# A change to a kernel

A Trainium2 kernel in raw Bass. Each change is traced through the code before it is run; then its result is given, and at the end why.

## The inputs

The reference program's inputs, by name, type and shape:

~~~text
x: float32 [8, 512, 256]
ctx_1024: float32 [8, 64, 256]
condB_tau: float32 [8]
fside_BxS2_0: float32 [8, 64]
condB_pt: float32 [8]
_lenS2: int32 [8]
L0_xcond_Wq: float32 [256, 256]
L0_xcond_bq: float32 [256]
L0_xcond_Wk: float32 [256, 256]
L0_xcond_bk: float32 [256]
L0_xcond_Wv: float32 [256, 256]
L0_xcond_bv: float32 [256]
L0_xcond_Wo: float32 [256, 256]
L0_xcond_bo: float32 [256]
L0_ffn_gate_w: float32 [256, 8]
L0_ffn_w1: float32 [8, 256, 512]
L0_ffn_b1: float32 [8, 512]
L0_ffn_ln1_g: float32 [8, 512]
L0_ffn_ln1_b: float32 [8, 512]
L0_ffn_w2: float32 [8, 512, 256]
L0_ffn_b2: float32 [8, 256]
L0_ffn_ln_g: float32 [256]
L0_ffn_ln_b: float32 [256]
L1_xcond_Wq: float32 [256, 256]
L1_xcond_bq: float32 [256]
L1_xcond_Wk: float32 [256, 256]
L1_xcond_bk: float32 [256]
L1_xcond_Wv: float32 [256, 256]
L1_xcond_bv: float32 [256]
L1_xcond_Wo: float32 [256, 256]
L1_xcond_bo: float32 [256]
L1_ffn_W1: float32 [256, 1024]
L1_ffn_b1: float32 [1024]
L1_ffn_quantum_phases: float32 [1024]
L1_ffn_quantum_weights_real: float32 [1024]
L1_ffn_quantum_weights_imag: float32 [1024]
L1_ffn_W2: float32 [1024, 256]
L1_ffn_b2: float32 [256]
L2_xcond_W_a: float32 [256, 256]
L2_xcond_W_c: float32 [256, 512]
L2_ffn_router_w: float32 [8, 256]
L2_ffn_w1: float32 [8, 1024, 256]
L2_ffn_b1: float32 [8, 1024]
L2_ffn_w2: float32 [8, 256, 1024]
L2_ffn_b2: float32 [8, 256]
L3_xcond_Wq: float32 [256, 256]
L3_xcond_bq: float32 [256]
L3_xcond_Wk: float32 [256, 256]
L3_xcond_bk: float32 [256]
L3_xcond_Wv: float32 [256, 256]
L3_xcond_bv: float32 [256]
L3_xcond_Wo: float32 [256, 256]
L3_xcond_bo: float32 [256]
L3_ffn_w_gate: float32 [1024, 256]
L3_ffn_w_up: float32 [1024, 256]
L3_ffn_w_down: float32 [256, 1024]
~~~

## The kernel

This version passes the check below. Parts that the changes do not touch are left out, as marked.

~~~python
from contextlib import ExitStack
import numpy as np
import concourse.bass as bass
from concourse import mybir
F32 = mybir.dt.float32
BF16 = mybir.dt.bfloat16
I32 = mybir.dt.int32
U32 = mybir.dt.uint32
ALU = mybir.AluOpType
ACT = mybir.ActivationFunctionType
AX = mybir.AxisListType
P = 128
NB, SEQ, D = 8, 512, 256
TPB = SEQ // P
NT = NB * TPB
DC = D // P
# ... lines 17 to 28 left out
MAGIC = 1.5 * 2.0 ** 23
# ... lines 30 to 78 left out
class Core:
    def __init__(self, nc, ctx, a):
# ... lines 81 to 92 left out
        self.mean = sb("mean", [P, NT])
        self.rstd = sb("rstd", [P, NT])
# ... lines 95 to 111 left out
    def xt(self, n):
        return self.x[:, bass.ds(n * D, D)]
# ... lines 114 to 171 left out
class Norm:
# ... lines 173 to 177 left out
    def statistics(self, dve, n, at=None):
        at = self.k.xt(n) if at is None else at
        dve.bn_stats(self.k.stats[:, bass.ds(n, 1), :], at).then_inc(self.taken, 1)
    def moments(self, dve, b):
# ... lines 182 to 185 left out
        mean = k.mean[:, tiles]
        dve.wait_ge(self.taken, (b + 1) * TPB)
        dve.tensor_tensor(d, me, mo, ALU.subtract).then_inc(ch, 1)
        dve.tensor_tensor(m2, ve, vo, ALU.add).then_inc(ch, 1)
        dve.tensor_tensor(mean, me, mo, ALU.add).then_inc(ch, 1)
        dve.wait_ge(ch, 5 * b + 3)
        dve.scalar_tensor_tensor(v, d, 0.25, d, ALU.mult, ALU.mult).then_inc(ch, 1)
        dve.tensor_scalar(mean, mean, 0.5 if self.shift is None else -0.5, None, ALU.mult)
# ... lines 194 to 196 left out
    def root(self, pool, b):
        k, tiles = self.k, bass.ds(b * TPB, TPB)
        pool.wait_ge(self.var, b + 1)
        pool.tensor_tensor(k.rstd[:, tiles], k.lnt[:, 2, tiles], k.half[:, tiles], ALU.pow).then_inc(self.done, 1)
        if self.shift is not None:
            pool.wait_ge(self.done, b + 1)
            pool.tensor_tensor(self.shift[:, tiles], k.mean[:, tiles], k.rstd[:, tiles], ALU.mult).then_inc(self.centred, 1)
class Arrival:
# ... lines 205 to 219 left out
    def add(self, dve, b):
        k = self.k
        for n in range(b * TPB, (b + 1) * TPB):
            self.landed(dve, n)
            for j, added in enumerate((self.part, self.whole)):
                dve.scalar_tensor_tensor(k.xt(n), self.rows(j, n), k.wt[j][:, n:n + 1], k.xt(n),
# ... lines 226 to 231 left out
    def add_first(self, pool, n):
        k = self.k
        pool.wait_ge(self.scaled, n - 2 * TPB + 1)
        pool.tensor_tensor(k.xt(n), k.xt(n), self.rows(0, n), ALU.add).then_inc(self.part, 1)
    def add_second(self, dve, n):
# ... lines 237 to 239 left out
        dve.scalar_tensor_tensor(k.xt(n), self.rows(1, n), k.wt[1][:, n:n + 1], k.xt(n),
# ... lines 241 to 254 left out
def attention(nc, k, L):
# ... lines 256 to 260 left out
    with ctx:
# ... lines 262 to 277 left out
        sc_b = [ps(f"{nm}sc{c}", [P, W]) for c in range(2)]
# ... lines 279 to 284 left out
        z_done, xb_done = sem(nm + "z_done"), sem(nm + "xb_done")
# ... lines 286 to 304 left out
        with nc.Block() as block:
# ... lines 306 to 318 left out
            def _(pool):
# ... lines 320 to 326 left out
                def add_bias(b):
                    pool.wait_ge(z_done, b + 1)
# ... lines 329 to 361 left out
            def _(pe):
                def turn(b, c):
                    if c == 0:
                        pe.wait_ge(z_done, b + 1)
# ... lines 366 to 477 left out
            def _(act):
                def normalise(b):
                    act.wait_ge(centred, b + 1)
                    wait_pos(act, filled, FILLS * (b - 1) + ZT + 1)
                    for t in range(TPB):
                        n = b * TPB + t
                        o = act.activation(z[:, t, :], k.xt(n), ACT.Identity, bias=shift[:, n:n + 1],
                                           scale=k.rstd[:, n:n + 1])
                    o.then_inc(z_done, 1)
# ... lines 487 to 500 left out
                def step(b, s):
                    more = b + 1 < NB
                    for t in range(TPB):
# ... lines 504 to 529 left out
                        if t == 3 and b + 2 < NB:
                            normalise(b + 2)
# ... lines 532 to 536 left out
                normalise(0)
# ... lines 538 to 541 left out
                else:
                    normalise(1)
# ... lines 544 to 549 left out
                if normed:
                    for j in range(TOPK):
                        normed.scale(act, j, 2)
                    normalise(1)
# ... lines 554 to 557 left out
            def _(dve):
                def centre():
                    dve.scalar_tensor_tensor(shift[:, :], k.mean[:, :], -1.0, k.rstd[:, :],
# ... lines 561 to 584 left out
                def softmax(n, t):
# ... lines 586 to 589 left out
                    for g in range(GROUPS):
                        dve.wait_ge(s_max, 2 * n + g + 1)
                        dve.tensor_tensor(pr[t % 2][:, g * W:(g + 1) * W].rearrange("p (h l) -> p h l", h=HPC), wide[g],
                                          mx[g][:, :, None].to_broadcast([P, HPC, S]),
                                          ALU.subtract).then_inc(s_sub, 1)
# ... lines 595 to 598 left out
                def residual(n):
                    dve.wait_ge(y_ps, n + 1)
                    dve.tensor_tensor(k.xt(n), out_b[:, 0:D], k.xt(n), ALU.add).then_inc(x_added, 1)
                    dve.wait_ge(x_added, n + 1)
                    out_norm.statistics(dve, n)
                def split_delta():
# ... lines 605 to 610 left out
                    then(3, dve.tensor_tensor(rest[:, :], rest[:, :], part[0][:, :], ALU.subtract))
                    then(4, dve.tensor_copy(part[1][:, :], rest[:, :]))
                    then(5, dve.tensor_tensor(rest[:, :], rest[:, :], part[1][:, :], ALU.subtract))
# ... lines 614 to 693 left out
def dispatch(nc, k, L):
# ... lines 695 to 698 left out
    with ctx:
# ... lines 700 to 739 left out
        (w_in, centred, z_done, zT_ps, zT_copied, lg_ps, lg_read, v, chosen_done, place_ps, gap_done, gap_exp,
         hot_done, slot_done, hi_done, lo_done, ids_ps) = (
            sem(nm + c) for c in ("w_in", "centred", "z_done", "zT_ps", "zT_copied", "lg_ps", "lg_read", "v",
                                  "chosen", "place_ps", "gap", "gap_exp", "hot", "slot", "hi", "lo", "ids_ps"))
        with nc.Block() as block:
            @block.sync
            def _(sp):
# ... lines 747 to 749 left out
                for b in range(NB):
                    sp.wait_ge(z_done, b + 1)
# ... lines 752 to 760 left out
            def _(pe):
                def turn(b, s):
                    pe.wait_ge(z_done, b + 1)
# ... lines 764 to 801 left out
            def _(act):
                def normalise(b):
                    wait_pos(act, zT_ps, b - Z + 1)
                    if b >= Z:
                        act.wait_ge(stored[b % Z], 16 * (b // Z))
                    for t in range(TPB):
                        n = b * TPB + t
                        o = act.activation(z[b % Z][:, t * D:(t + 1) * D], k.xt(n), ACT.Identity,
                                           bias=shift[:, n:n + 1], scale=k.rstd[:, n:n + 1])
                    o.then_inc(z_done, 1)
# ... lines 812 to 816 left out
                normalise(0)
                normalise(1)
                for b in range(NB):
                    copy(b, b % 2)
                    if b + 2 < NB:
                        normalise(b + 2)
# ... lines 823 to 830 left out
            def _(pool):
                if L == 0:
                    pool.wait_ge(post_in, 16)
                    for b in range(NB):
                        pool.wait_ge(z_done, b + 1)
# ... lines 836 to 843 left out
            def _(dve):
# ... lines 845 to 867 left out
                then(dve.scalar_tensor_tensor(shift[:, :], k.mean[:, :], -1.0, k.rstd[:, :], ALU.mult, ALU.mult))
# ... lines 869 to 883 left out
                then(dve.tensor_tensor(total[:, :, :], src[:, :, :], chosen[:, :, :], ALU.subtract))
                dve.sem_inc(chosen_done, 1)
                dve.tensor_tensor(gap[:, :], top[1][:, :], top[0][:, :], ALU.subtract).then_inc(gap_done, 1)
# ... lines 887 to 900 left out
                then(dve.tensor_scalar(turn_of[:, :], turn_of[:, :], MAGIC, None, ALU.add))
                then(dve.tensor_scalar(turn_of[:, :], turn_of[:, :], MAGIC, None, ALU.subtract))
                then(dve.scalar_tensor_tensor(slot16[:, :], turn_of[:, :], -float(P), rank[:, :], ALU.mult, ALU.add))
                then(dve.tensor_scalar(tiles[:, :], tiles[:, :], P - 1.0, 1.0 / P, ALU.add, ALU.mult))
                then(dve.tensor_scalar(tiles[:, :], tiles[:, :], -(0.5 - 0.5 / P), MAGIC, ALU.add, ALU.add))
                then(dve.tensor_scalar(tiles[:, :], tiles[:, :], MAGIC, None, ALU.subtract))
# ... lines 907 to 913 left out
                then(dve.tensor_tensor(start[:, :], end[:, :], tiles[:, :], ALU.subtract))
# ... lines 915 to 955 left out
def experts(nc, k, L):
# ... lines 957 to 963 left out
    with ctx:
# ... lines 965 to 981 left out
        y_b = ps(nm + "py", [P, 512])
# ... lines 983 to 990 left out
        with nc.Block() as block:
# ... lines 992 to 1057 left out
            def _(dve):
# ... lines 1059 to 1072 left out
                def centre(j, s):
                    dve.wait_ge(rsq, j + 1)
                    dve.tensor_scalar(h[s][:, :], h[s][:, :], mv[s][:, 0:1], rs[s][:, :],
                                      ALU.subtract, ALU.mult).then_inc(h_ready, 1)
# ... lines 1077 to 1238 left out
class NormedArrival:
# ... lines 1240 to 1290 left out
    def normalise_sum(self, act, b):
        act.wait_ge(self.u_norm.centred, b + 1)
        for t in range(TPB):
            n, at = b * TPB + t, self.u[b % 2][:, t, :]
            o = act.activation(at, at, ACT.Identity, bias=self.u_shift[:, n:n + 1], scale=self.k.rstd[:, n:n + 1])
# ... lines 1296 to 1347 left out
def quantum_ffn(nc, k):
# ... lines 1349 to 1353 left out
    with ctx:
# ... lines 1355 to 1365 left out
        w_in, v, sc = k.f1_in, sem(nm + "v"), sem(nm + "sc")
        z_done, b_done, zT_ps, zT_copied, h_ps, u_done, near_done, frac, sine, mixed, q_done, y_ps, x_added = (
            sem(nm + n) for n in ("z", "b", "zT_ps", "zT_copied", "h_ps", "u", "near", "frac", "sine",
                                  "mixed", "q", "y_ps", "x"))
        with nc.Block() as block:
# ... lines 1371 to 1374 left out
            def _(pool):
                pool.wait_ge(w_in, 64)
                def bias(b):
                    pool.wait_ge(z_done, b + 1)
# ... lines 1379 to 1386 left out
            def _(dve):
# ... lines 1388 to 1402 left out
                then(dve.tensor_scalar(kt, th, 1.0 / TWO_PI, MAGIC, ALU.mult, ALU.add))
                then(dve.tensor_scalar(kt, kt, MAGIC, None, ALU.subtract))
# ... lines 1405 to 1410 left out
                for j in range(2):
                    then(dve.tensor_scalar(half_t[:, j, :], turn_t[:, j, :], MAGIC, None, ALU.add))
                    then(dve.tensor_scalar(half_t[:, j, :], half_t[:, j, :], MAGIC, None, ALU.subtract))
                    then(dve.tensor_tensor(half_t[:, j, :], turn_t[:, j, :], half_t[:, j, :], ALU.subtract))
                dve.wait_ge(sc, 1)
# ... lines 1416 to 1421 left out
                def normalise(b, s, t):
                    m = b * TPB + t
                    if t == 0:
                        wait_pos(dve, zT_ps, b - 1)
                    o = dve.tensor_scalar(z[s][:, t, :], k.xt(m), k.mean[:, bass.ds(m, 1)],
                                          k.rstd[:, bass.ds(m, 1)], ALU.subtract, ALU.mult)
                    if t == TPB - 1:
                        o.then_inc(z_done, 1)
                def fraction(m, f):
                    r = f % HS
                    dve.wait_ge(u_done, m + 1)
                    dve.tensor_scalar(near[f % 2][:, :], u[r][:, :], MAGIC, MAGIC, ALU.add,
                                      ALU.subtract).then_inc(near_done, 1)
                    dve.wait_ge(near_done, m + 1)
                    dve.tensor_tensor(u[r][:, :], u[r][:, :], near[f % 2][:, :], ALU.subtract).then_inc(frac, 1)
# ... lines 1437 to 1451 left out
                def residual(b, t):
                    m = b * TPB + t
                    dve.wait_ge(y_ps, m + 1)
                    dve.tensor_tensor(k.xt(m), yb[t % 2][:, 0:D], k.xt(m), ALU.add).then_inc(x_added, 1)
# ... lines 1456 to 1459 left out
                def step(b, s, after):
                    dve.wait_ge(b_done, b + 1)
                    def between(f):
                        if f < TPB and after(2):
                            normalise(b + 2, s, f)
# ... lines 1465 to 1468 left out
                    if after(1):
# ... lines 1470 to 1475 left out
                for b in range(2):
                    for t in range(TPB):
                        normalise(b, b, t)
# ... lines 1479 to 1481 left out
            def _(act):
                act.wait_ge(v, F1_CHAIN - 5)
                act.activation(cs[:, :, :], half_t[:, :, :], ACT.Sin, scale=TWO_PI).then_inc(sc, 1)
# ... lines 1485 to 1506 left out
                def step(b, s, after):
                    if after(1):
                        hidden(b + 1, lambda f: copy(b + 2, s) if f == 6 and after(2) else None)
                over_batches_ahead(act, step)
            @block.tensor
            def _(pe):
                pe.wait_ge(w_in, 64)
                def turn(b, s):
                    pe.wait_ge(z_done, b + 1)
# ... lines 1516 to 1544 left out
                def step(b, s, after):
                    if after(1):
                        pe.wait_ge(zT_copied, b + 2)
                    for f in range(FC):
                        if after(1):
                            hidden(b + 1, 1 - s, f)
                        second(b, s, f)
                        if f == 5 and after(2):
# ... lines 1553 to 1555 left out
def window_attention(nc, k):
# ... lines 1557 to 1559 left out
    with ctx:
# ... lines 1561 to 1579 left out
        (z_done, zT_ps, zT_copied, c_ps, c_read, s_ps, s_read, s_masked, s_max, s_sub, e_done, s_sum, s_rec,
# ... lines 1581 to 1584 left out
        with nc.Block() as block:
# ... lines 1586 to 1594 left out
            def _(dve):
# ... lines 1596 to 1604 left out
                then(dve.tensor_scalar(lo[:, :], pt[:, :], WINDOW, 0.0, ALU.subtract, ALU.max))
# ... lines 1606 to 1609 left out
                then(dve.tensor_scalar(neg[:, :, :], keep[:, :, :], 1.0, 1e9, ALU.subtract, ALU.mult))
                then(dve.tensor_scalar(dist[:, :], pt[:, :], k.cst[:, C_P:C_P + 1], None, ALU.subtract))
                then(dve.tensor_tensor(dist[:, :], dist[:, :], dist[:, :], ALU.mult))
                dve.wait_ge(ga, 1)
                def normalise(b, s):
                    wait_pos(dve, zT_ps, b - 1)
                    for t in range(TPB):
                        m = b * TPB + t
                        o = dve.tensor_scalar(z[s][:, t, :], k.xt(m), k.mean[:, bass.ds(m, 1)],
                                              k.rstd[:, bass.ds(m, 1)], ALU.subtract, ALU.mult)
                    o.then_inc(z_done, 1)
# ... lines 1621 to 1625 left out
                def softmax(b, s, between):
# ... lines 1627 to 1637 left out
                    dve.tensor_tensor(p, p, bt(mx), ALU.subtract).then_inc(s_sub, 1)
# ... lines 1639 to 1654 left out
                def step(b, s, after):
                    softmax(b, s, lambda: None if is_first(b) else residual(b - 1, 1 - s))
                    if after(1):
                        prepare(b + 1, 1 - s)
                    if after(2):
                        normalise(b + 2, s)
                    if not is_first(b):
                        statistics(b - 1)
                normalise(0, 0)
                normalise(1, 1)
# ... lines 1665 to 1673 left out
            def _(act):
# ... lines 1675 to 1680 left out
                def step(b, s, after):
                    act.wait_ge(s_sub, b + 1)
                    act.activation(pr[s][:, :, :], pr[s][:, :, :], ACT.Exp).then_inc(e_done, 1)
                    if after(1):
# ... lines 1685 to 1696 left out
            def _(pe):
                pe.wait_ge(w_in, 64)
                def turn(b, s):
                    pe.wait_ge(z_done, b + 1)
# ... lines 1701 to 1708 left out
                    for c in range(DC):
                        for kk in range(DC):
                            pe.matmul(cb[:, c * S:(c + 1) * S], wa[:, kk, c * P:(c + 1) * P], cx[s][:, kk, 0, :],
                                      start=(kk == 0), stop=(kk == DC - 1))
                    for kk in range(DC):
                        mm = pe.matmul(cb[:, D:2 * D], cx[s][:, kk, :, :].rearrange("p j l -> p (j l)"), wc[:, kk, :],
                                       start=(kk == 0), stop=(kk == DC - 1))
                    mm.then_inc(c_ps, 1)
                def scores(b, s):
                    pe.wait_ge(zT_copied, b + 1)
                    pe.wait_ge(c_read, b + 1)
                    wait_pos(pe, s_read, b)
                    for t in range(TPB):
                        for kk in range(DC):
                            mm = pe.matmul(sbk[:, t * S:(t + 1) * S], zT[s][:, kk, t * P:(t + 1) * P], ac[s][:, kk, :],
                                           start=(kk == 0), stop=(kk == DC - 1))
                    mm.then_inc(s_ps, 1)
                def step(b, s, after):
                    if after(1):
                        turn(b + 1, 1 - s)
                        prepare(b + 1, 1 - s)
                    pe.wait_ge(p_done, b + 1)
                    for g in range(TPB // 2):
                        mm = pe.transpose(tb[:, g * P:(g + 1) * P],
                                          pr[s][:, 2 * g:2 * g + 2, :].rearrange("p t l -> p (t l)"), k.ident)
                    mm.then_inc(t_ps, 1)
                    if after(1):
                        scores(b + 1, 1 - s)
                    pe.wait_ge(t_copied, b + 1)
                    for t in range(TPB):
                        m = b * TPB + t
                        wait_pos(pe, t_done, m - 1)
                        for kk in range(DC):
                            pe.matmul(yb[t % 2][:, 0:D], zT[s][:, kk, t * P:(t + 1) * P], wc[:, DC + kk, :],
                                      start=(kk == 0), stop=False)
                        half = slice(t % 2 * S, (t % 2 + 1) * S)
                        pe.matmul(yb[t % 2][:, 0:D], pT[half, t // 2 * P:(t // 2 + 1) * P], cc[s][half, :],
                                  start=False, stop=True).then_inc(y_ps, 1)
                turn(0, 0)
                prepare(0, 0)
                scores(0, 0)
                over_batches_ahead(pe, step)
def ternary_ffn(nc, k, out):
    ctx, sb, ps, sem = scoped(k)
    nm = "f3_"
    a = k.a
    FC = F3 // P
    with ctx:
        z = [sb(f"{nm}z{s}", [P, TPB, D]) for s in range(2)]
        xT = [sb(f"{nm}xT{s}", [P, DC, SEQ], BF16) for s in range(2)]
        am, zd, sc = (sb(nm + n, [P, TPB]) for n in ("am", "zd", "sc"))
        sg = [sb(f"{nm}sg{s}", [P, TPB]) for s in range(2)]
        su = [sb(f"{nm}su{s}", [P, TPB]) for s in range(2)]
        g_ = [sb(f"{nm}g{s}", [P, F3]) for s in range(2)]
        h = [sb(f"{nm}h{s}", [P, F3]) for s in range(2)]
        hm, hd, hs = ([sb(f"{nm}{n}{s}", [P, 1]) for s in range(2)] for n in ("hm", "hd", "hs"))
        hw = sb(nm + "hw", [P, TPB])
        h_gain = sem(nm + "h_gain")
        hT = [sb(f"{nm}hT{s}", [P, FC, P], BF16) for s in range(2)]
        up, down = sb(nm + "up", [P, 1]), sb(nm + "down", [P, 1])
        wq = {c: sb(nm + "wq" + c, [P, 2 * F3], BF16) for c in "gud"}
        wsum, wmean, wscale = (sb(nm + n, [P, 3]) for n in ("wsum", "wmean", "wscale"))
        xb = ps(nm + "xb", [P, SEQ])
        gb, ub = ps(nm + "gb", [P, F3]), ps(nm + "ub", [P, F3])
        hb = ps(nm + "hb", [P, FC, P])
        yb = ps(nm + "yb", [P, 512])
        w_in, v, tot_ps, magic_set = k.f3_in, sem(nm + "v"), sem(nm + "tot"), sem(nm + "magic")
        w_clip, w_done = sem(nm + "w_clip"), sem(nm + "w_done")
        z_done, z_max, z_clip, z_scale, z_gain, z_round, x_ps, x_copied = (
            sem(nm + n) for n in ("z", "z_max", "z_clip", "z_scale", "z_gain", "z_round", "x_ps", "x_copied"))
        g_ps, u_ps, g_done, h_done, h_max, h_clip, h_scale, h_round, h_tp, h_copied, y_ps, x_added = (
            sem(nm + n) for n in ("g_ps", "u_ps", "g_done", "h", "h_max", "h_clip", "h_scale", "h_round",
                                  "h_tp", "h_copied", "y_ps", "x"))
        stored = sem(nm + "stored")
        wg = wq["g"][:, :].rearrange("p (c f) -> p c f", c=DC)
        wu = wq["u"][:, :].rearrange("p (c f) -> p c f", c=DC)
        wd = wq["d"][:, :].rearrange("p (c f) -> p c f", c=FC)
        raw = k.f3_raw
        with nc.Block() as block:
            @block.gpsimd
# ... lines 1789 to 1794 stand in the diff
                def then(op):
                    n[0] += 1
                    op.then_inc(v, 1)
                    dve.wait_ge(v, n[0])
                def normalise(b, s, tiles):
                    wait_pos(dve, x_ps, DC * b - DC)
                    for t in tiles:
                        m = b * TPB + t
                        dve.tensor_scalar(z[s][:, t, :], k.xt(m), k.mean[:, bass.ds(m, 1)], k.rstd[:, bass.ds(m, 1)],
                                          ALU.subtract, ALU.mult).then_inc(z_done, 1)
                def scales(b, s):
                    dve.wait_ge(z_done, TPB * (b + 1))
                    wait_pos(dve, z_round, TPB * b)
                    dve.tensor_reduce(am[:, :], z[s][:, :, :], AX.X, ALU.max, apply_absolute_value=True).then_inc(z_max, 1)
                    dve.wait_ge(z_max, b + 1)
                    dve.tensor_scalar(zd[:, :], am[:, :], 1e-5, 1.0 / 127.0, ALU.max, ALU.mult).then_inc(z_clip, 1)
                    dve.wait_ge(z_clip, b + 1)
                    dve.reciprocal(sc[:, :], zd[:, :]).then_inc(z_scale, 1)
                def gains(s):
                    dve.tensor_scalar(sg[s][:, :], zd[:, :], wmean[:, 0:1], None, ALU.mult).then_inc(z_gain, 1)
                    dve.tensor_scalar(su[s][:, :], zd[:, :], wmean[:, 1:2], None, ALU.mult)
                def product(m, t, s):
                    dve.wait_ge(g_done, m + 1)
                    dve.wait_ge(u_ps, m + 1)
                    dve.scalar_tensor_tensor(h[t % 2][:, :], ub[:, :], su[s][:, t:t + 1], g_[t % 2][:, :],
                                             ALU.mult, ALU.mult).then_inc(h_done, 1)
                def hidden_scale(m, t):
                    u = t % 2
                    dve.wait_ge(h_done, m + 1)
                    dve.tensor_reduce(hm[u][:, :], h[u][:, :], AX.X, ALU.max, apply_absolute_value=True).then_inc(h_max, 1)
                    dve.wait_ge(h_max, m + 1)
                    dve.tensor_scalar(hd[u][:, :], hm[u][:, :], 1e-5, 1.0 / 127.0, ALU.max, ALU.mult).then_inc(h_clip, 1)
                    dve.wait_ge(h_clip, m + 1)
                    dve.reciprocal(hs[u][:, :], hd[u][:, :]).then_inc(h_scale, 1)
                    dve.tensor_scalar(hw[:, t:t + 1], hd[u][:, :], wmean[:, 2:3], None, ALU.mult).then_inc(h_gain, 1)
                def residual(m, t):
                    dve.wait_ge(y_ps, m + 1)
                    dve.wait_ge(h_gain, m + 1)
                    dve.scalar_tensor_tensor(k.xt(m), yb[:, 0:D], hw[:, t:t + 1], k.xt(m),
                                             ALU.mult, ALU.add).then_inc(x_added, 1)
                def step(b, s, after):
                    for t in range(TPB):
                        m = b * TPB + t
                        if t < TPB - 1:
                            product(m + 1, t + 1, s)
                        elif after(1):
                            product(m + 1, 0, 1 - s)
                        if t < TPB - 1 or after(1):
# ... lines 1843 to 1850 stand in the diff
                dve.wait_ge(w_in, 48)
                for j in range(3):
                    dve.tensor_reduce(wsum[:, j:j + 1], raw[j][:, :], AX.X, ALU.add,
                                      apply_absolute_value=True).then_inc(v, 1)
                n[0] = 3
                normalise(0, 0, range(TPB))
                scales(0, 0)
                dve.wait_ge(tot_ps, 1)
                then(dve.tensor_scalar(wmean[:, :], yb[:, 0:3], 1.0 / (D * F3), 1e-5, ALU.mult, ALU.max))
                then(dve.reciprocal(wscale[:, :], wmean[:, :]))
                gains(0)
                for j in range(3):
                    then(dve.tensor_scalar(raw[j][:, :], raw[j][:, :], wscale[:, j:j + 1], 1.0, ALU.mult, ALU.min))
                    dve.tensor_scalar(raw[j][:, :], raw[j][:, :], -1.0, MAGIC, ALU.max, ALU.add).then_inc(w_clip, 1)
                normalise(1, 1, range(TPB))
                scales(1, 1)
                gains(1)
                product(0, 0, 0)
                hidden_scale(0, 0)
                over_batches_ahead(dve, step)
                residual(NT - 1, TPB - 1)
            @block.scalar
            def _(act):
                def round_z(b, s, tiles):
                    act.wait_ge(z_scale, b + 1)
                    for t in tiles:
                        act.activation(z[s][:, t, :], z[s][:, t, :], ACT.Identity, bias=up[:, :],
                                       scale=sc[:, t:t + 1]).then_inc(z_round, 1)
                def copy(b, s, c):
                    act.wait_ge(x_ps, DC * b + c + 1)
                    act.activation(xT[s][:, c, :], xb[:, :], ACT.Identity, bias=down[:, :]).then_inc(x_copied, 1)
                def silu(m, t, s):
                    act.wait_ge(g_ps, m + 1)
                    act.activation(g_[t % 2][:, :], gb[:, :], ACT.Silu, scale=sg[s][:, t:t + 1]).then_inc(g_done, 1)
                def round_h(m, t):
                    act.wait_ge(h_scale, m + 1)
                    act.activation(h[t % 2][:, :], h[t % 2][:, :], ACT.Identity, bias=up[:, :],
                                   scale=hs[t % 2][:, :]).then_inc(h_round, 1)
                def copy_h(m, t):
                    act.wait_ge(h_tp, m + 1)
                    act.activation(hT[t % 2][:, :, :], hb[:, :, :], ACT.Identity, bias=down[:, :]).then_inc(h_copied, 1)
                def step(b, s, after):
                    for t in range(TPB):
                        m = b * TPB + t
                        round_h(m, t)
                        if t == 1 and after(1):
                            copy(b + 1, 1 - s, 0)
                        if t < TPB - 2:
                            silu(m + 2, t + 2, s)
                        elif after(1):
                            act.wait_ge(z_gain, b + 2)
                            silu(m + 2, t + 2 - TPB, 1 - s)
# ... lines 1903 to 1912 stand in the diff
                    copy(0, 0, c)
                for j, c in enumerate("gud"):
                    act.wait_ge(w_clip, j + 1)
                    act.activation(wq[c][:, :], raw[j][:, :], ACT.Identity, bias=down[:, :]).then_inc(w_done, 1)
                    if j == 1:
# ... lines 1918 to 1924 stand in the diff
                def turn(b, s, c):
                    pe.wait_ge(z_round, TPB * (b + 1))
                    wait_pos(pe, x_copied, DC * b + c)
                    for t in range(TPB):
                        mm = pe.transpose(xb[:, t * P:(t + 1) * P], z[s][:, t, c * P:(c + 1) * P], k.ident)
                    mm.then_inc(x_ps, 1)
                def layer(dst, w, t, s):
                    for j in range(F3 // 512):
                        for c in range(DC):
                            mm = pe.matmul(dst[:, j * 512:(j + 1) * 512], xT[s][:, c, t * P:(t + 1) * P],
                                           w[:, c, j * 512:(j + 1) * 512], start=(c == 0), stop=(c == DC - 1))
                    return mm
                def gate(m, t, s):
                    wait_pos(pe, g_done, m)
                    layer(gb, wg, t, s).then_inc(g_ps, 1)
                def lift(m, t, s):
                    wait_pos(pe, h_done, m)
                    layer(ub, wu, t, s).then_inc(u_ps, 1)
                def turn_h(m, t):
                    pe.wait_ge(h_round, m + 1)
                    wait_pos(pe, h_copied, m)
                    for f in range(FC):
                        mm = pe.transpose(hb[:, f, :], h[t % 2][:, f * P:(f + 1) * P], k.ident)
                    mm.then_inc(h_tp, 1)
                def second(m, t):
                    pe.wait_ge(h_copied, m + 1)
                    wait_pos(pe, x_added, m)
                    for f in range(FC):
                        mm = pe.matmul(yb[:, 0:D], hT[t % 2][:, f, :], wd[:, f, :], start=(f == 0), stop=(f == FC - 1))
                    mm.then_inc(y_ps, 1)
                def step(b, s, after):
                    for t in range(TPB):
                        m = b * TPB + t
                        ahead = (m + 2, t + 2, s) if t < TPB - 2 else (m + 2, t + 2 - TPB, 1 - s)
                        more = t < TPB - 2 or after(1)
                        if t == TPB - 2 and after(1):
                            pe.wait_ge(x_copied, DC * b + 2 * DC)
                        if more:
                            gate(*ahead)
                        turn_h(m, t)
                        if t == 1 and after(1):
                            turn(b + 1, 1 - s, 1)
                        if more:
                            lift(*ahead)
                        second(m, t)
                        if t == 0 and after(1):
                            turn(b + 1, 1 - s, 0)
                pe.wait_ge(v, 3)
                pe.matmul(yb[:, 0:3], k.cst[:, C_ONE:C_ONE + P], wsum[:, :], start=True, stop=True).then_inc(tot_ps, 1)
                for c in range(DC):
                    turn(0, 0, c)
                pe.wait_ge(x_copied, DC)
                pe.wait_ge(w_done, 1)
                gate(0, 0, 0)
                pe.wait_ge(w_done, 2)
                lift(0, 0, 0)
                gate(1, 1, 0)
                pe.wait_ge(w_done, 3)
                lift(1, 1, 0)
                over_batches_ahead(pe, step)
            @block.sync
            def _(sp):
                def step(b, s, first, last):
                    sp.wait_ge(x_added, b * TPB + TPB)
                    xs = k.x[:, bass.ds(b * (TPB * D), TPB * D)].rearrange("p (t d) -> p t d", t=TPB)
                    sp.dma_start(out[bass.ds(b, 1)].rearrange("b (t p) d -> p (b t) d", p=P), xs).then_inc(stored, 16)
                over_batches(sp, step)
                sp.wait_ge(stored, 16 * NB)
def load_early(nc, k, load):
    with nc.Block() as block:
        @block.sync
        def _(sp):
            load(sp, k)
def store_stage(nc, k, out):
    ctx, sb, ps, sem = scoped(k)
    with ctx:
        stored = sem("stored")
        with nc.Block() as block:
            @block.sync
            def _(sp):
# ... lines 2005 to 2009 left out
def build(nc, a, out, stages="a0 m0 a1 f1 w2 m2 a3 f3"):
    nothing = lambda sp: None
    with ExitStack() as ctx:
# ... lines 2013 to 2019 left out
        def run(st, ahead=nothing):
# ... lines 2021 to 2025 left out
            elif st[0] == "m":
                after = [L for L in layers if L > int(st[1])]
                k.next_att = after[0] if after and layers[0] <= int(st[1]) else None
# ... lines 2029 to 2135 left out
~~~

## The check

Each version is built for the chip and then run in the instruction-level simulator with its race detector on. The run must end, and the outputs must be finite and agree with the reference within bounds. A version can fail by a data race, a semaphore race, a deadlock, NaN or inf, wrong values, a read of memory that it has not written, or a refusal by the build. The simulator fills memory that was never written with NaN and refuses most reads of bytes that still belong to an earlier tile. The race detector takes semaphore waits and drains, with what follows from them, as order. Queue order serves between TensorE's matmuls and transposes, except in the row-tile case below; on another engine it does not order a compute instruction's write after an earlier compute instruction's read, whatever the distance. It also counts as data races, when nothing orders them, two engines on one PSUM bank and 32-partition quadrant, reads included; two matmuls from different row tiles of one tiling mode into one bank and quadrant; and two Pool instructions in which different Q7 cores both read or both write the same 16 partitions, the cores being counted from each operand's start partition. A wait on an engine's compute instruction covers its earlier compute instructions. Most reads of SBUF or PSUM bytes last written under another tensor's name are refused, padding included.

## Change 1, to the kernel above

~~~diff
--- before.py
+++ after.py
@@ -1789,6 +1789,20 @@
             def _(pool):
                 pool.memset(up[:, :], MAGIC).then_inc(magic_set, 1)
                 pool.memset(down[:, :], -MAGIC).then_inc(magic_set, 1)
+                def normalise(b, s):
+                    pool.wait_ge(x_ps, DC * (b - 1))
+                    for t in range(TPB):
+                        m = b * TPB + t
+                        pool.tensor_scalar(z[s][:, t, :], k.xt(m), k.mean[:, m:m + 1], k.rstd[:, m:m + 1],
+                                           ALU.subtract, ALU.mult).then_inc(z_done, 1)
+                def round_z(b, s):
+                    pool.wait_ge(z_scale, b + 1)
+                    for t in range(TPB):
+                        pool.tensor_scalar(z[s][:, t, :], z[s][:, t, :], sc[:, t:t + 1], MAGIC,
+                                           ALU.mult, ALU.add).then_inc(z_round, 1)
+                for b in range(2, NB):
+                    normalise(b, b % 2)
+                    round_z(b, b % 2)
             @block.vector
             def _(dve):
                 n = [0]
@@ -1843,8 +1857,6 @@
                             hidden_scale(m + 1, (t + 1) % TPB)
                         if not (is_first(b) and t == 0):
                             residual(m - 1, (t - 1) % TPB)
-                        if t < 2 and after(2):
-                            normalise(b + 2, s, (2 * t, 2 * t + 1))
                         if t == 2 and after(2):
                             scales(b + 2, s)
                             gains(s)
@@ -1903,10 +1915,6 @@
                         if t == 1 and after(1):
                             copy(b + 1, 1 - s, 1)
                         copy_h(m, t)
-                        if t == 0 and after(1):
-                            round_z(b + 1, 1 - s, (2, 3))
-                        if t == TPB - 1 and after(2):
-                            round_z(b + 2, s, (0, 1))
                 act.wait_ge(magic_set, 2)
                 round_z(0, 0, range(TPB))
                 for c in range(DC):
@@ -1918,7 +1926,7 @@
                         act.wait_ge(z_gain, 1)
                         silu(0, 0, 0)
                 silu(1, 1, 0)
-                round_z(1, 1, (0, 1))
+                round_z(1, 1, range(TPB))
                 over_batches_ahead(act, step)
             @block.tensor
             def _(pe):
~~~

### Trace

1. The hunks, in order.
   - Hunk 1 adds Pool functions `normalise(b, s)` and `round_z(b, s)` and a loop for b = 2..7. They touch `z[s]`, `k.xt`, `k.mean`, `k.rstd`, `sc`, and the semaphores `x_ps`, `z_done`, `z_scale`, `z_round`.
   - Hunk 2 removes the Vector `normalise(b + 2, s, ...)` calls at t = 0 and 1, with their wait on `x_ps`.
   - Hunk 3 removes the ScalarE `round_z` calls in `step`, with their waits on `z_scale`.
   - Hunk 4 makes the ScalarE prologue round all four tiles of batch 1.

2. Operand legality. The Pool operands are `z`, `x`, `mean`, `rstd` and `sc`, all from `sb`, so no PSUM is touched. The Trainium skill's GPSIMD Engine Reference bars only PSUM operands here. Shapes are [P, 256] with [P, 1] scalars, and MAGIC is an immediate. Every source has an earlier writer: `x`, `mean` and `rstd` from previous stages, and `sc` from `scales`. No tensor is added, so space is unchanged.

3. Numbers. ScalarE formed z*sc + MAGIC with a fused multiply-add. Pool does `ALU.mult, ALU.add`, which may round once more before the integer rounding. Only near ties can differ. `copy` still subtracts MAGIC through `down`. This is a small effect.

4. Counts of `z_round`. ScalarE adds 4 for batch 0 and 4 for batch 1, giving 8. Pool adds 4 for each of batches 2..7, ending at 32. `turn(b, s, c)` waits for `TPB * (b + 1)`: 8 for b = 1, 12 for b = 2, 32 for b = 7. Can Pool's first increments mix with ScalarE's? Pool's `round_z(2)` waits for `z_scale` 3, which comes from `scales(2)`, and that first does `wait_pos(dve, z_round, TPB * b)`, that is 8. The two producers are therefore ordered on this semaphore.

5. Reuse of `sc` and `zd`. `scales(b)` overwrites `sc` after `z_round` reaches 4b, so the Pool reads of batch b-1 are complete. `sc` is closed by that wait, `zd` by the wait on `z_max`.

6. Deadlock, first trip. Pool `normalise(2)` needs `x_ps` 2, from `turn(0, 0, c)` for c = 0, 1 in the PE prologue. `round_z(2)` needs `z_scale` 3 from DVE step 0, t = 2. Pool `normalise(3)` needs `x_ps` 4: turn(1, ., 0) at PE t = 0 and turn(1, ., 1) at t = 1, both needing `z_round` 8 from the ScalarE prologue. That prologue call needs `z_scale` 2 from the DVE prologue. In a middle trip, b = 3, `scales(5)` needs `z_done` 24, hence Pool `normalise(5)` with `x_ps` 8, hence turn(4), which runs in PE step 3 at t = 0 and 1. It needs `z_round` 20 from `round_z(4)`, whose `scales(4)` belonged to step 2. Last, `scales(7)` in step 5 needs `z_done` 32 and turn(6), on the same pattern. No cycle appears.

7. Overwriting `z[0]` in Pool `normalise(2)`. Its earlier users are DVE's write and reduce, ScalarE's rounding and PE's transposes. `x_ps` 2 follows the transposes, which waited for `z_round` 4. That rounding waited for `z_scale` 1, which follows the reduce. The buffer is free. The same chain with `x_ps` 4 frees `z[1]` for batch 3.

8. Pool's `round_z(2)` reads its own `normalise` output. `z_scale` 3 follows `scales(2)`, which waits for `z_done` 12. That needs all 8 of DVE's and all 4 of Pool's batch 2 increments, if no batch 3 increment can arrive early. Batch 3 comes later on Pool, behind the `z_scale` 3 wait. Closed.

9. Counts of `z_done`. DVE adds 4 in `normalise(0, 0, ...)` and 4 in `normalise(1, 1, ...)`; Pool adds from batch 2 on. For `scales(0)`, waiting for 4, could Pool contribute? Pool needs `x_ps` 2, hence `z_round` 4, hence `z_scale` 1, which is after that wait. Only DVE feeds it.

10. For `scales(1)`, `dve.wait_ge(z_done, TPB * (b + 1))` waits for 8. Is Pool's batch 2 ordered after DVE's batch 1? Pool's only gate is `pool.wait_ge(x_ps, DC * (b - 1))`, value 2. Its chain is `v` 3, `tot_ps`'s matmul on PE, `z_round` 4, and `x_copied` 1. ScalarE's copy of chunk 0 needs only `x_ps` 1. Nothing in this chain needs `normalise(1, 1, range(TPB))`.

11. Meanwhile DVE, after `scales(0)`, waits for `tot_ps`, computes `wmean` and `wscale`, then does six passes over `raw[j]` of 2*F3 columns, three of them awaited, and only then `normalise(1, 1, ...)`. Pool has four 256-column tiles to do. So `z_done` can go from 4 to 8 on Pool's increments alone, before DVE's batch 1 instructions have even started; this looks the likely schedule. The two engines' increments are unordered in any case.

12. Consequence at `scales(1)`. The value 8 can be made of 4 from batch 0 plus four of eight increments from two engines. That wait is the only thing between DVE's writes of `z[1]` and its `tensor_reduce` of `z[1]`. The Trainium skill's VectorE: DVE Perf Modes page warns that the DRAIN does not make a same-engine read after write safe. A read-after-write on `z[1]` therefore also follows, as a second effect of the same fault. The old code had DVE as sole incrementer of `z_done`.

13. Weighing. Operands, deadlock, buffer reuse and `z_round` close. The fault is `z_done` at 8, met by unordered increments of DVE and Pool, present on every schedule. The ambiguous wait comes before the reduce whose data race it causes, so a semaphore race is forecast, with a data race as the next candidate.

Verdict before the run: it fails with a semaphore race (chance of passing: 4 in 100).

### Result

The version failed with a semaphore race.

~~~text
SemaphoreRace: DVE (I-16318) waits for semaphore $208 f3_z >= 8, which can be met by Pool (I-16222) (incremented it to 5), Pool (I-16223) (incremented it to 6), Pool (I-16224) (incremented it to 7), Pool (I-16225) (incremented it to 8) and also by DVE (I-16313) (incremented it to 9), DVE (I-16314) (incremented it to 10), DVE (I-16315) (incremented it to 11), DVE (I-16316) (incremented it to 12): on hardware the wait may pass after either.
~~~

## Trying a fix

Step 10 of the trace found this fault: DVE's wait for `f3_z` >= 8 in `scales(1, 1)` can be met by Pool's increments to 5..8 or by DVE's, here 9..12. Pool's first increment needs an order after DVE's batch 1, which one Pool wait for `z_done` 8 supplies.

~~~diff
--- before.py
+++ after.py
@@ -1801,4 +1801,5 @@
                         pool.tensor_scalar(z[s][:, t, :], z[s][:, t, :], sc[:, t:t + 1], MAGIC,
                                            ALU.mult, ALU.add).then_inc(z_round, 1)
+                pool.wait_ge(z_done, 2 * TPB)
                 for b in range(2, NB):
                     normalise(b, b % 2)
~~~

Before Pool's first increment the count holds only DVE's eight, so the wait for 8 in `scales(1, 1)` is exact, and Pool's increments follow those it counts. Later batches stay behind `z_scale`. DVE's batch 1 needs nothing from Pool's loop, so no cycle arises. The remaining risks are Pool's separate rounding of multiply and add near ties, and a fault in left-out lines; both look small. Chance of passing: 88 in 100.

The patched version passed the check.

The pass confirms the named cause: with Pool held until `z_done` is 8, the detector no longer objects; the patched version was not run on a chip. The added line cures the fault by real order. It gives up the overlap of Pool's batch 2 `normalise` with DVE's `raw[j]` passes. A semaphore of Pool's own, awaited in `scales` from batch 2 on, would be another place to mend.

## Why change 1 failed

The message names one wait that two different sets of increments can meet. An increment that a `wait_ge` does not count is safe when it is ordered after that wait or after the increments that the wait counts. In the original, DVE was the only incrementer of `z_done`, so its queue supplied that order.

Chip harm is unclear. The wait can really pass early, and the Trainium skill (VectorE: DVE Perf Modes) says the DRAIN does not make a same-engine read after write safe. Its measured tile case reads the tail just written, whereas this reduce likely reaches the last tile after three others. Not run.

The trace in hindsight. The forecast was right, by the right cause. Steps 10 and 11 decided it.

Step 6 is false twice. "`x_ps` 8, hence turn(4)": two increments per batch make 8 complete with turn(3), in PE step 2, which needs `z_round` 16 from `round_z(3)`. For `scales(7)`, "turn(6)" should be turn(5): `normalise(7)` waits for `x_ps` 12. The finding of no cycle survives.

Step 12's second effect, the unguarded read of `z[1]`, is absent from the patched version, where the wait for `z_done` 8 counts only DVE. That version's pass also supports the small rounding effect of step 3, on the check's inputs.

To carry over. When work moves to a second engine that keeps incrementing the same semaphore, check for each early wait that the new engine's increments which it does not count are ordered after that wait or after the increments that it counts; a buffer-free wait such as `x_ps` 2 need not give either order.
